# A change to a kernel

A Trainium2 kernel in raw Bass. Each change is traced through the code before it is run; then its result is given, and at the end why.

## The inputs

The reference program's inputs, by name, type and shape:

~~~text
x: float32 [8, 512, 512]
ctx_1024: float32 [8, 512, 512]
mask_BxS2_bk0: bool [8, 512]
L0_attn_w_qkv: float32 [512, 1536]
L0_attn_b_qkv: float32 [1536]
L0_attn_w_dense: float32 [512, 512]
L0_attn_b_dense: float32 [512]
L0_xattn_Wq: float32 [512, 512]
L0_xattn_bq: float32 [512]
L0_xattn_Wk: float32 [512, 512]
L0_xattn_bk: float32 [512]
L0_xattn_Wv: float32 [512, 512]
L0_xattn_bv: float32 [512]
L0_xattn_Wo: float32 [512, 512]
L0_xattn_bo: float32 [512]
L0_ffn_Wg: float32 [512, 8]
L0_ffn_bg: float32 [8]
L0_ffn_W1: float32 [8, 512, 512]
L0_ffn_b1: float32 [8, 512]
L0_ffn_W2: float32 [8, 512, 512]
L0_ffn_b2: float32 [8, 512]
~~~

## The kernel

This version passes the check below. Parts that the changes do not touch are left out, as marked.

~~~python
import concourse.bass as bass
from concourse import mybir
from collections import namedtuple
from contextlib import ExitStack
ALU = mybir.AluOpType
ACT = mybir.ActivationFunctionType
AX_X = mybir.AxisListType.X
F32 = mybir.dt.float32
F32R = mybir.dt.float32r
BF16 = mybir.dt.bfloat16
I32 = mybir.dt.int32
U8 = mybir.dt.uint8
P = 128
B, S, D = 8, 512, 512
H, HD = 16, 32
KT = D // P
NB = S // P
G, J = 4, 4
N_EXPERT = 8
DX = D + 4
# ... lines 21 to 27 stand in the diff
    LAYERS = 2
    NB_ALL = LAYERS * B
    NG = NB_ALL * G
    FIRST_CROSS = B * G
# ... lines 32 to 38 stand in the diff
        return 0 <= b < NB_ALL
    def crosses(b):
        return b >= B
    def is_cross(n):
        return n >= FIRST_CROSS
    def in_groups(n):
        return 0 <= n < NG
    def third(n):
        b, g = divmod(n, G)
        what, of, t = (("v", b, 3), ("wo", b - 1, 1), ("wo", b - 1, 3), ("v", b + 1, 1))[g]
        return (what, of, t) if in_batch(of) and (what, of) != ("wo", NB_ALL - 1) else None
    def fourth(n):
        b, g = divmod(n, G)
        what, of, t = (("wo", b - 1, 0), ("wo", b - 1, 2), ("v", b + 1, 0), ("v", b + 1, 2))[g]
# ... lines 53 to 59 left out
    def finished(n, q):
        if q == 0:
            return unit(n - 1, 3)
        return unit(n, {4: 0, 10: 1, 14: 2}[q]) if q in (4, 10, 14) else None
    def turned_aux(n, q):
        b, g = divmod(n, G)
        if g == 1 and in_batch(b + 1) and crosses(b + 1) and q in (6, 8, 10, 14):
            return ("c", b + 1, min((q - 6) // 2, 3))
        return None
    def turned_s(n, q):
# ... lines 70 to 81 stand in the diff
            return None
        at_step = ({(0, 13): 0, (0, 14): 1, (0, 15): 2, (1, 9): 3} if crosses(b + 1) else
# ... lines 84 to 92 left out
    def normalized(n, q):
        b, g = divmod(n, G)
        if g != 1 or not in_batch(b + 1):
            return None
# ... lines 97 to 126 stand in the diff
              False: ((("x", 3),), (("r", 0), ("r", 2)), (("r", 1), ("r", 3)), (("x", 0),), (("x", 1),), (("x", 2),))}
    load_q = {True: {("r", 0): (3, 4), ("x", 3): (1, 5), ("r", 3): (2, 2), ("c", 0): (3, 3), ("c", 2): (1, 7),
                     ("r", 1): (1, 11), ("c", 1): (3, 5), ("c", 3): (1, 9), ("r", 2): (1, 15),
# ... lines 130 to 136 stand in the diff
    for e in range(RING):
        seq = [(what, b - 1 if what == "r" else b + 1, t) for b in range(-1, NB_ALL + 1) for what, t in shares[crosses(b + 1)][e]]
# ... lines 139 to 145 left out
        for i, key in enumerate(seq):
# ... lines 147 to 151 left out
        for (what, t), (g, q) in load_q[crosses(b + 1)].items():
# ... lines 153 to 168 left out
    with ExitStack() as ctx:
        def sb(nm, shape, dt=F32):
            return ctx.enter_context(nc.sbuf_tensor(f"attn_{nm}", shape, dt))
        def ps(nm, shape):
            return ctx.enter_context(nc.psum_tensor(f"attn_{nm}", shape, F32))
        def sem(nm):
            return ctx.enter_context(nc.semaphore(f"attn_{nm}"))
        W = [sb("w_high", [P, KT, 4, D], F32R), sb("w_low", [P, KT, 4, D], F32R)]
        stack = sb("stack", [P, 2, 2, J, S], F32R)
        xT = [sb("xT_high", [P, KT, S], F32R), sb("xT_low", [P, KT, S], F32R)]
        cT = [sb("cT_high", [P, KT, S], F32R), sb("cT_low", [P, KT, S], F32R)]
        oT = [sb("oT_high", [P, ORING, S], F32R), sb("oT_low", [P, ORING, S], F32R)]
        V = sb("V", [P, VRING, D])
# ... lines 182 to 193 stand in the diff
        ln_const = sb("ln_const", [P, 3, 2])
# ... lines 195 to 202 stand in the diff
        raw_high, raw_done = sem("raw_high"), sem("raw_done")
        const_loaded, const_step = sem("const_loaded"), sem("const_step")
        mask_loaded, mask_ready, mask_stored = sem("mask_loaded"), sem("mask_ready"), sem("mask_stored")
        tri_ready, tri_stored, tri_loaded = sem("tri_ready"), sem("tri_stored"), sem("tri_loaded")
        swap_loaded, swap_high, swap_done = [sem(f"swap_loaded_{i}") for i in range(4)], sem("swap_high"), sem("swap_done")
        swap_copied = sem("swap_copied")
# ... lines 209 to 224 stand in the diff
        in_rows, mid_rows, out_rows, ctx_rows = [a.rearrange("b (t p) d -> b p t d", p=P) for a in (x_in, x_mid, x_out, ctx_in)]
# ... lines 226 to 234 stand in the diff
        N_CONST = 15
        N_STEP = 9
        def wait_unit(eng, u):
            eng.wait_ge(pj_full, unit_at[u] + 1)
        def unit_bank(u):
            return pj[:, bank_at[u][0]]
        def unit_taken(eng, u):
# ... lines 242 to 254 stand in the diff
            e, i = row_at[key]
            eng.wait_ge(rows_loaded[e], 16 * (i + 1))
        def stacked_by(m, j):
            return stacked_by_pool if is_cross(m) and j == POOL_HEAD else stacked[j]
        def wait_head(eng, m, j):
            mine = max(m - FIRST_CROSS, -1)
            masks = 2 * (mine // G) + min(mine % G, 1) + 1 if mine >= 0 else 0
# ... lines 262 to 268 stand in the diff
            return bias[:, int(is_cross(n)), which, n % G:n % G + 1]
        def source(what, b):
            return cT if what != "q" and crosses(b) else xT
        def wait_swap(eng, s, k, done):
            eng.wait_ge(done, swap_no[s, k] + 1)
        block = ctx.enter_context(nc.Block())
        def weight_views(i):
            src, to, of = weights[i]
            raw = raw_buffers[i]
            return src, raw, [to(W[h]) for h in range(2)], of(raw)
        N_SPLIT = 2 * KT + 1
        def split_views(i):
            if i == 2 * KT:
                _, _, to, of = weight_views(KT)
                return KT, to, of
            _, _, to, of = weight_views(i % KT)
            what = slice(0, 2) if i < KT else slice(2, 3)
# ... lines 286 to 299 left out
        def wait_to_stack(eng, m, j):
            unit_taken(eng, ("k", m))
            unit_taken(eng, ("q", m))
            if m >= 2:
                eng.wait_ge(st_full, Q * (m - 2) + J * (NB - 1) + j + 1)
        @block.sync
        def _(sp):
            def load_row(key):
                what, b, t = key
                old = row_before[key]
                if old:
# ... lines 311 to 317 stand in the diff
                if what == "tri":
                    sp.dma_start(row_block(key)[:, 0:S // 2], scratch_tri).then_inc(loaded, 16)
                elif what == "bias":
                    sp.dma_start(row_block(key), b_out.partition_broadcast(P)).then_inc(loaded, 16)
                elif what == "c":
                    sp.dma_start(row_block(key), ctx_rows[b - B][:, t]).then_inc(loaded, 16)
# ... lines 324 to 338 left out
            for i in range(len(weights)):
                src, raw, _, _ = weight_views(i)
                sp.dma_start(raw_dst(raw, src), src).then_inc(raw_loaded[i], 16)
            load_biases(nc, sp, bias, const_loaded)
            sp.wait_ge(tri_stored, 16)
            sp.dma_start(cT[1][:, 0, S // 2:S].bitcast(F32), scratch_tri).then_inc(tri_loaded, 16)
            for n, q in steps:
                m, j = n + 2, q - J * (NB - 1)
# ... lines 347 to 352 stand in the diff
                for key in load_at.get((n, q), ()):
                    if key not in early:
                        load_row(key)
                if q == 7 and 1 <= n <= 4:
                    sp.dma_start(scratch_w[n - 1], cross_weights[n - 1]).then_inc(swap_copied, 16)
# ... lines 358 to 368 left out
        def _(pool):
            pool.memset(tri_f32.bitcast(BF16), 0.0).then_inc(tri_ready, 1)
            pool.wait_ge(tri_ready, 1)
            pool.affine_select(out=tri_f32.bitcast(BF16), in_=tri_f32.bitcast(BF16), compare_op=ALU.is_ge, fill=LOWEST, base=S - P,
                               pattern=[[-1, S]], channel_multiplier=1).then_inc(tri_ready, 1)
# ... lines 374 to 380 stand in the diff
            pool.affine_select(out=ident[:], in_=ident[:], compare_op=ALU.not_equal, fill=1.0, base=0,
                               pattern=[[-1, P]], channel_multiplier=1).then_inc(const_step, 1)
            pool.dma_start(mask_u8.bitcast(I32), mask_in).then_inc(mask_loaded, 16)
            def layernorm_scale(b, half):
# ... lines 385 to 389 left out
                pool.wait_ge(ln_ready, 4 * i + 2)
                pool.tensor_tensor(nmr[:, c], mv[:, c, 0], rstd[:, c], ALU.mult).then_inc(ln_ready, 1)
                pool.wait_ge(ln_ready, 4 * i + 3)
                pool.tensor_tensor(nmr[:, c], nmr[:, c], ln_const[:, 2], ALU.mult).then_inc(ln_ready, 1)
            def mask_diagonal(n, kb, half):
                pool.wait_ge(exp_done, Q * n + J * kb + 2 * half + 2)
# ... lines 396 to 413 stand in the diff
                    pool.wait_ge(biased[t], 16 * b)
                to = (out_rows[b - B] if crosses(b) else mid_rows[b])[:, t]
                pool.dma_start(to, (b_out if crosses(b) else b_mid).partition_broadcast(P), accum_op=ALU.add).then_inc(biased[t], 16)
            for half in range(2):
# ... lines 418 to 424 stand in the diff
            pool.tensor_scalar(mask_f32, mask_u8, LOWEST, None, ALU.mult).then_inc(mask_ready, 1)
            pool.wait_ge(mask_ready, 1)
            pool.dma_start(scratch_mask, mask_f32).then_inc(mask_stored, 16)
            pool.wait_ge(mask_stored, 16)
            pool.sem_inc(const_step, 1)
            for n, q in steps:
                if q % J >= 2 and in_groups(n) and not is_cross(n):
                    mask_diagonal(n, q // J, q % J - 2)
# ... lines 433 to 441 stand in the diff
                if scaled(n, q):
                    layernorm_scale(*scaled(n, q))
        @block.scalar
        def _(act):
# ... lines 446 to 450 left out
            def normalize(b, t):
                to = row_block(("x", b, t))
                act.wait_ge(ln_ready, 4 * (2 * b + t // 2 + 1))
                act.activation(to, to, ACT.Identity, scale=rstd[:, t:t + 1], bias=nmr[:, t:t + 1]).then_inc(xn_ready, 1)
            def high_of_rows(key):
                what, b, t = key
# ... lines 457 to 459 left out
                to = (cT if what == "c" else xT)[0]
                act.copy(to[:, :, t * P:(t + 1) * P], turned_bank(key)).then_inc(high_done, 1)
            def high_of_qk(u):
                which, m = "qk".index(u[0]), u[1]
                if m >= 1 and u[0] == "k":
                    for j in range(J):
                        wait_head(act, m - 1, j)
# ... lines 467 to 511 stand in the diff
                act.copy(W[0][:, k, s], W[1][:, k, s].bitcast(F32)).then_inc(swap_high, 1)
            for t in range(NB):
                normalize(0, t)
            for n, q in steps:
# ... lines 516 to 520 left out
                    act.wait_ge(const_loaded, 16 * N_CONST)
                if (n, q) == (-1, 0):
# ... lines 523 to 553 stand in the diff
        def _(dve):
            def low_of_weights(i):
                dve.wait_ge(raw_high, i + 1)
                _, (high, low), raw = split_views(i)
                dve.tensor_tensor(low, raw, high.bitcast(F32), ALU.subtract).then_inc(raw_done, 1)
            def row_stats(b, t):
# ... lines 560 to 563 left out
                dve.bn_stats(stats[:, t], row_block(("x", b, t))).then_inc(ln_stats, 1)
                dve.wait_ge(ln_stats, 2 * i + 1)
                dve.bn_aggr(mv[:, t], stats[:, t]).then_inc(ln_stats, 1)
            def low_of_rows(key):
                what, b, t = key
                dve.wait_ge(high_done, hi_at[key] + 1)
# ... lines 570 to 578 stand in the diff
                dve.scalar_tensor_tensor(out=stage[:, 3 * which], in0=unit_bank(u), scalar=bias_of(m, which),
                                         in1=stage_f32[:, 1 + which], op0=ALU.add,
# ... lines 581 to 623 stand in the diff
                to = row_block(("r", LAST, t))
                wait_row(dve, ("r", LAST, t))
                wait_row(dve, BIAS_AT)
                dve.tensor_tensor(to, to, row_block(BIAS_AT), ALU.add).then_inc(last_biased, 1)
            def add_last_rows(t):
                to = row_block(("r", LAST, t))
# ... lines 630 to 632 left out
            def add_rows(u):
                _, b, t = u
                to = row_block(("r", b, t))
# ... lines 636 to 646 left out
            for n, q in steps:
                if (n, q) == (-3, 15):
                    low_of_weights(0)
                if (n, q) == (-2, 1):
                    for i in range(1, 2 * KT):
                        low_of_weights(i)
# ... lines 653 to 659 stand in the diff
                if n == FIRST_CROSS - 3:
                    for key in found[:1]:
# ... lines 662 to 664 left out
                        low_of_rows(t)
# ... lines 666 to 687 stand in the diff
                    row_stats(*measured(n, q))
                before = divmod(Q * n + q - 1, Q)
                if before in swap_at:
                    low_of_swap(*swap_at[before])
                if n == NG - 1 and q >= NB * (J - 1):
                    add_last_bias(q - NB * (J - 1))
            for t in range(NB):
# ... lines 695 to 723 stand in the diff
                if k == 0:
                    i, nth = bank_at[u]
                    if nth >= 1:
                        pe.wait_ge(pj_free[i], nth)
# ... lines 728 to 736 left out
                for i, (x, y) in enumerate(SPLIT):
# ... lines 738 to 745 left out
                    else:
                        _, b, t = u
                        if i == 0:
                            pe.wait_ge(oT_ready, G * b + k + 1)
                        op = pe.matmul(bank, oT[x][:, (G * b + k) % ORING, t * P:(t + 1) * P], W[y][:, k, 3],
                                       start=start, stop=stop)
                if k == KT - 1:
# ... lines 753 to 784 stand in the diff
                if not is_cross(n):
                    pe.wait_ge(masked, 2 * (NB * n + kb + 1))
                for j in range(J):
                    cols = slice((g * J + j) * HD, (g * J + j + 1) * HD)
# ... lines 789 to 810 stand in the diff
                for i, (x, y) in enumerate(SPLIT):
                    op = pe.matmul(last_bank[t], oT[x][:, (G * LAST + k) % ORING, t * P:(t + 1) * P], W[y][:, k, 3],
                                   start=k == 0 and i == 0, stop=k == KT - 1 and i == len(SPLIT) - 1)
                if k == KT - 1:
# ... lines 815 to 821 stand in the diff
                    scores_T(n, q // J, q % J)
                for key in found[:1]:
# ... lines 824 to 827 left out
                    chunk(u, k)
# ... lines 829 to 835 stand in the diff
                            turn(t)
                for key in found[1:]:
# ... lines 838 to 840 left out
                if q % J == 0:
# ... lines 842 to 849 stand in the diff
                last_chunk(t, KT - 1)
def expert_layer(nc, x_in, x_out, Wg, bg, W1, b1, W2, b2):
    N = B * S
    NT = N // P
    E = N_EXPERT
    TOK = 2 * P
    R = TOK // P
    RING, B2_RING = 4, 2
# ... lines 858 to 890 left out
    with ExitStack() as ctx:
        def sb(nm, shape, dt=F32):
            return ctx.enter_context(nc.sbuf_tensor(f"moe_{nm}", shape, dt))
        def ps(nm, shape):
            return ctx.enter_context(nc.psum_tensor(f"moe_{nm}", shape, F32))
        def sem(nm):
            return ctx.enter_context(nc.semaphore(f"moe_{nm}"))
# ... lines 898 to 902 left out
        rows = sb("rows", [P, RING, R, DX])
# ... lines 904 to 912 left out
        ident = sb("ident", [P, P])
# ... lines 914 to 917 left out
        def carve(flat):
            used = [0]
            def take(n, dt=F32):
                words = n if dt in (F32, I32) else (n + 1) // 2
                part = flat[:, used[0]:used[0] + words]
# ... lines 923 to 928 left out
        turned = [free[s // NB][:, (s % NB) * D:(s % NB + 1) * D] for s in range(2 * NB)]
# ... lines 930 to 950 left out
        ones = take(P)
# ... lines 952 to 962 left out
        top, first, total = take(NT), take(NT), take(NT)
# ... lines 964 to 979 left out
        py = ps("py", [P, R, D])
# ... lines 981 to 989 left out
        const_step, const_loaded = sem("const_step"), sem("const_loaded")
# ... lines 991 to 1213 left out
            def normalize(T):
                act.wait_ge(gathered[T.slot], T.landed + 16 * T.R)
                act.sem_inc(waited, 1)
                for r in range(T.R):
                    act.activation(xn[:, r], rows[:, T.slot, r, 0:D], ACT.Identity, scale=rows[:, T.slot, r, D + 1:D + 2],
                                   bias=rows[:, T.slot, r, D + 2:D + 3]).then_inc(normed, 1)
# ... lines 1220 to 1614 left out
def kernel(**inputs):
# ... lines 1616 to 1621 left out
    for name in _INS:
# ... lines 1623 to 1626 left out
        args.append(nc.dram_tensor(f"in_{name}_dram", a.shape, _mybir.dt.from_np(a.dtype), kind="ExternalInput").ap())
    args.append(nc.dram_tensor("out_0_dram", (B, S, D), _mybir.dt.float32, kind="ExternalOutput").ap())
# ... lines 1629 to 1631 left out
~~~

## The check

Each version is built for the chip and then run in the instruction-level simulator with its race detector on. The run must end, and the outputs must be finite and agree with the reference within bounds. A version can fail by a data race, a semaphore race, a deadlock, NaN or inf, wrong values, a read of memory that it has not written, or a refusal by the build. The simulator fills memory that was never written with NaN and refuses most reads of bytes that still belong to an earlier tile.

## Change 1, to the kernel above

~~~diff
--- before.py
+++ after.py
@@ -21,7 +21,8 @@
 EPS = 1e-5
 LOWEST = -(2.0 ** 100)
 SCALE = float(HD) ** -0.5
-ROW_MASK, ROW_MAX = 96, 97
+ROW_MASK, ROW_LSE = 96, 97
+LARGEST = 2.0 ** 127
 SPLIT = ((0, 0), (0, 1), (1, 0))
 def attention_layers(nc, x_in, x_mid, x_out, ctx_in, mask_in, scratch_mask, scratch_tri, scratch_w,
                      self_weights, cross_weights, load_biases, b_mid, b_out):
@@ -32,7 +33,8 @@
     Q = J * NB
     VRING, ORING = 5, 5
     POOL_HEAD = 3
-    N_SCORES = (2, 1, 1, 2, 1, 1, 2, 1, 1, 2, 1, 1, 0, 0, 0, 0)
+    N_SCORES = (2, 1, 1, 1, 1, 1, 2, 1, 2, 1, 1, 1, 0, 0, 0, 1)
+    AHEAD = 1
     CHUNKS = ((), (0, 1), (2,), (3,), (), (4,), (5,), (6,), (), (7,), (8,), (9,), (), (10, 11), (12, 13), (14, 15))
     steps = [(n, q) for n in range(-G, NG + G) for q in range(Q)]
     def in_batch(b):
@@ -70,12 +72,12 @@
         b, g = divmod(n, G)
         return ("x", b + 1, q - 12) if g == 1 and in_batch(b + 1) and q >= 12 else None
     def scores_of(n, q):
+        if q == Q - 1:
+            return [(n + 2, 0, i) for i in range(AHEAD)] if in_groups(n + 2) else []
         if not in_groups(n + 1):
             return []
-        first = sum(N_SCORES[:q])
+        first = AHEAD + sum(N_SCORES[:q])
         return [(n + 1, i // NB, i % NB) for i in range(first, first + N_SCORES[q])]
-    def adds_before(n):
-        return 6 * n
     def measured(n, q):
         b, g = divmod(n, G)
         if not in_batch(b + 1):
@@ -97,30 +99,32 @@
         t = ({3: 0, 4: 1, 12: 2, 13: 3} if crosses(b + 1) else {3: 0, 4: 1, 5: 2, 6: 3}).get(q)
         return None if t is None or b < 0 else (b + 1, t)
     banks = [[], []]
-    units, aux, s_seq, his = [], [], [], []
+    units, ring, score_seq, turned_seq, his = [], [], [], [], []
     for n, q in steps:
         for u, k in chunks_of(n, q):
             if k == 0:
                 units.append(u)
                 banks[u in (unit(n, 1), unit(n, 3))].append(u)
-        if turned_aux(n, q):
-            aux.append(turned_aux(n, q))
-        if q == 0 and in_groups(n - 1):
-            aux.append(("den", n - 1))
+        found, turned = scores_of(n, q), [t for t in (turned_aux(n, q), turned_s(n, q)) if t]
+        ring += found[:1]
+        if q == Q - 1:
+            ring += turned
         if q == 13 and in_groups(n + 1):
-            aux.append(("mT", n + 1))
-        s_seq += scores_of(n, q)[:1]
-        if turned_s(n, q):
-            s_seq.append(turned_s(n, q))
-        s_seq += scores_of(n, q)[1:]
+            ring.append(("mT", n + 1))
+        if q < Q - 1:
+            ring += turned
+        ring += found[1:]
+        score_seq += found
+        turned_seq += turned
         u = finished(n, q)
         if u and u[0] in ("k", "q"):
             his.append(u)
         his += [t for t in (turned_aux(n, q), turned_s(n, q)) if t]
     unit_at = {u: i for i, u in enumerate(units)}
     bank_at = {u: (i, k) for i in range(2) for k, u in enumerate(banks[i])}
-    aux_at = {key: i for i, key in enumerate(aux)}
-    s_at = {key: i for i, key in enumerate(s_seq)}
+    ring_at = {key: i for i, key in enumerate(ring)}
+    score_at = {key: i for i, key in enumerate(score_seq)}
+    turned_at = {key: i for i, key in enumerate(turned_seq)}
     hi_at = {key: i for i, key in enumerate(his)}
     shares = {True: ((("r", 0), ("x", 3), ("r", 3)), (("c", 0), ("c", 2), ("r", 1)), (("c", 1), ("c", 3), ("r", 2)),
                      (("x", 0),), (("x", 1),), (("x", 2),)),
@@ -130,7 +134,7 @@
                      ("x", 0): (3, 5), ("x", 1): (3, 5), ("x", 2): (3, 5)},
               False: {("x", 0): (3, 5), ("x", 1): (3, 5), ("x", 2): (3, 5), ("x", 3): (3, 5),
                       ("r", 0): (3, 6), ("r", 1): (0, 8), ("r", 2): (1, 8), ("r", 3): (2, 4)}}
-    RING = len(shares[True])
+    RING, BANKS = len(shares[True]), 3
     LAST, SPARE = NB_ALL - 1, RING - 2
     TRI_AT, BIAS_AT = ("tri", B + 1, 0), ("bias", LAST + 1, 0)
     row_at, row_before = {}, {}
@@ -182,12 +186,13 @@
         probs = sb("probs", [P, 3, J, S])
         rows = sb("rows", [P, RING, D])
         stage = sb("stage", [P, 4, S], F32R)
-        o_sb = sb("o_sb", [P, S])
-        rec = sb("rec", [P, S])
         ident = sb("ident", [P, P])
-        ones = sb("ones", [P, HD])
-        m_neg = sb("m_neg", [Q, P], F32R)
+        zero = sb("zero", [P, 1], BF16)
+        lse_rows = sb("lse_rows", [Q, 2, P], F32R)
         m_col = sb("m_col", [P, 2, Q])
+        sum_col = sb("sum_col", [P, 2, Q])
+        log_col = sb("log_col", [P, Q])
+        lse_col = sb("lse_col", [P, Q])
         bias = sb("bias", [P, LAYERS, 3, G])
         stats = sb("stats", [P, NB, 6])
         mv = sb("mv", [P, NB, 2])
@@ -195,8 +200,7 @@
         rstd = sb("rstd", [P, NB])
         nmr = sb("nmr", [P, NB])
         pj = ps("pj", [P, 2, S])
-        extra = ps("extra", [P, S])
-        sS = ps("sS", [P, 2, S])
+        sS = ps("sS", [P, BANKS, S])
         sT = ps("sT", [P, 2, S])
         o_ps = ps("o_ps", [P, S])
         raw_loaded = [sem(f"raw_loaded_{i}") for i in range(KT + 1)]
@@ -209,16 +213,14 @@
         masked = sem("masked")
         rows_loaded = [sem(f"rows_loaded_{i}") for i in range(RING)]
         stacked, stacked_by_pool = [sem(f"stacked_{j}") for j in range(J)], sem("stacked_by_pool")
-        max_ready, max_stacked = sem("max_ready"), sem("max_stacked")
+        measured_max, summed_row = sem("measured_max"), sem("summed_row")
+        logged, lse_ready, lse_split, lse_stacked = sem("logged"), sem("lse_ready"), sem("lse_split"), sem("lse_stacked")
         stored = [sem(f"stored_{t}") for t in range(NB)]
         ln_stats, ln_ready, xn_ready = sem("ln_stats"), sem("ln_ready"), sem("xn_ready")
         pj_full, pj_free, high_done = sem("pj_full"), [sem("pj_free_0"), sem("pj_free_1")], sem("high_done")
-        aux_full, aux_free = sem("aux_full"), sem("aux_free")
-        s_full, s_free = sem("s_full"), sem("s_free")
+        ring_full, turned_free = sem("ring_full"), sem("turned_free")
         st_full, exp_done, pv_done = sem("st_full"), sem("exp_done"), sem("pv_done")
-        added, inverse_done = sem("added"), sem("inverse_done")
-        refined, o_scaled = sem("refined"), sem("o_scaled")
-        o_copied, o_divided, oT_high, oT_ready = sem("o_copied"), sem("o_divided"), sem("oT_high"), sem("oT_ready")
+        oT_high, oT_ready = sem("oT_high"), sem("oT_ready")
         last_full = sem("last_full")
         summed, biased, last_biased = sem("summed"), [sem(f"biased_{t}") for t in range(NB)], sem("last_biased")
         stage_f32, stack_f32 = stage[:].bitcast(F32), stack[:].bitcast(F32)
@@ -226,9 +228,9 @@
         weights = self_weights()
         raw_flat = probs[:].rearrange("p i j s -> p (i j s)")
         raw_buffers = [raw_flat[:, 3 * D * k:3 * D * (k + 1)] for k in range(KT)] + [V[:, 1:VRING].rearrange("p t d -> p (t d)")]
-        mask_f32 = o_sb[0:B, :]
+        mask_f32 = rows[0:B, 2]
         mask_u8 = V[0:B, 0, 0:S // 4].bitcast(U8)
-        tri_f32 = rec[:, 0:S // 2]
+        tri_f32 = rows[:, 1, 0:S // 2]
         tri_at = [flat.bitcast(BF16) for flat in (cT[1][:, 0, S // 2:S], rows[:, RING - 1, 0:S // 2])]
         LAST_CHUNKS = {(NG - 1, q): (i % NB, i // NB) for i, q in enumerate((1, 2, 3, 4, 5, 6, 7, 8, 9, 11, 13, 15))}
         last_bank = [pj[:, 0], pj[:, 1], sS[:, 0], sS[:, 1]]
@@ -242,13 +244,22 @@
             i, k = bank_at[u]
             eng.wait_ge(pj_free[i], k + 1)
         def wait_turned(eng, key):
-            if key[0] == "c":
-                eng.wait_ge(aux_full, aux_at[key] + 1)
+            eng.wait_ge(ring_full, ring_at[key] + 1)
+        def bank_of(key):
+            return sS[:, ring_at[key] % BANKS]
+        def turned_bank(key):
+            return bank_of(key).rearrange("p (k s) -> p k s", k=KT)
+        def ring_taken(eng, key):
+            if key[0] == "mT":
+                eng.wait_ge(lse_split, 2 * key[1] + 2)
+            elif key[0] in ("x", "c"):
+                eng.wait_ge(turned_free, turned_at[key] + 1)
             else:
-                eng.wait_ge(s_full, s_at[key] + 1)
-        def turned_bank(key):
-            bank = extra[:] if key[0] == "c" else sS[:, s_at[key] % 2]
-            return bank.rearrange("p (k s) -> p k s", k=KT)
+                eng.wait_ge(summed_row, score_at[key] + 1)
+        def column(m, j, qb):
+            return slice(NB * j + qb, NB * j + qb + 1)
+        def width_of(m, qb):
+            return S if is_cross(m) else (qb + 1) * P
         def row_block(key):
             return rows[:, row_at[key][0]]
         def wait_row(eng, key):
@@ -262,7 +273,7 @@
             before = FIRST_CROSS if is_cross(m) and j == POOL_HEAD else 0
             eng.wait_ge(stacked_by(m, j), 16 * N_PIECE * (m + 1 - before) + 16 * masks)
         def tile_of(n, kb):
-            return probs[:, (2 * n + (0, 1, 2, 1)[kb]) % 3]
+            return probs[:, (NB * n + kb) % 3]
         def from_q(n, kb):
             return 0 if is_cross(n) else kb * P
         def bias_of(n, which):
@@ -311,7 +322,7 @@
                     if old[0] == "r":
                         sp.wait_ge(stored[old[2]], 16 * (old[1] + 1))
                     elif old[0] == "tri":
-                        sp.wait_ge(s_free, s_at[FIRST_CROSS - 1, J - 1, NB - 1] + 1)
+                        sp.wait_ge(measured_max, Q * FIRST_CROSS)
                     else:
                         wait_turned(sp, old)
                 loaded = rows_loaded[row_at[key][0]]
@@ -347,6 +358,11 @@
                 if j >= 0 and in_groups(m) and not (is_cross(m) and j == POOL_HEAD) and not (m == 0 and j % 2):
                     wait_to_stack(sp, m, j)
                     stack_head(sp, m, j)
+                if q == 14 and in_groups(n + 1):
+                    for part in range(2):
+                        sp.wait_ge(lse_split, 2 * (n + 1) + part + 1)
+                        sp.dma_start(stack_f32[ROW_LSE + part:ROW_LSE + part + 1, (n + 1) % 2, 0].rearrange("o j s -> o (j s)"),
+                                     lse_rows[:, part].bitcast(F32)).then_inc(lse_stacked, 16)
                 u = finished(n - 1, 14) if q == 2 else finished(n, 0) if q == 3 else None
                 if u and u[0] == "wo":
                     store_row(u[1], u[2])
@@ -374,7 +390,7 @@
             pool.wait_ge(tri_ready, 2)
             pool.dma_start(scratch_tri, tri_f32).then_inc(tri_stored, 16)
             pool.memset(ident[:], 0.0).then_inc(const_step, 1)
-            pool.memset(ones[:], -1.0).then_inc(const_step, 1)
+            pool.memset(zero[:], 0.0).then_inc(const_step, 1)
             for i, value in enumerate((EPS, -0.5, -1.0)):
                 pool.memset(ln_const[:, i], value).then_inc(const_step, 1)
             pool.wait_ge(const_step, 5)
@@ -396,18 +412,10 @@
                 diag = tile_of(n, kb)[:, 2 * half:2 * half + 2, kb * P:(kb + 1) * P]
                 pool.affine_select(out=diag, in_=diag, compare_op=ALU.is_ge, fill=0.0, base=0,
                                    pattern=[[0, 2], [1, P]], channel_multiplier=-1).then_inc(masked, 1)
-            def add_probs(n, kb, j0, j1):
-                q0, js = from_q(n, kb), slice(j0, j1)
-                pool.wait_ge(exp_done, Q * n + J * kb + j1)
-                pool.wait_ge(pv_done, NB * n + 1)
-                if not is_cross(n):
-                    pool.wait_ge(masked, 2 * (NB * n + kb) + (j1 + 1) // 2)
-                if kb == 2:
-                    pool.wait_ge(added, adds_before(n) + j1)
-                total = tile_of(n, 0)[:, js, q0:S]
-                pool.tensor_tensor(total, total, tile_of(n, kb)[:, js, q0:S], ALU.add).then_inc(added, 1)
-            adds_at = {False: {6: ((1, 0, 1),), 8: ((1, 1, 2),), 10: ((1, 2, 3),), 11: ((1, 3, 4),), 12: ((2, 0, 2), (2, 2, 4))},
-                       True: {8: ((1, 0, 1), (1, 1, 2), (1, 2, 3), (1, 3, 4)), 12: ((2, 0, 2), (2, 2, 4))}}
+            def normalize(b, t):
+                to = row_block(("x", b, t))
+                pool.wait_ge(ln_ready, 4 * (2 * b + t // 2 + 1))
+                pool.tensor_scalar(to, to, rstd[:, t:t + 1], nmr[:, t:t + 1], ALU.mult, ALU.add).then_inc(xn_ready, 1)
             def add_bias(b, t):
                 pool.wait_ge(stored[t], 16 * (b + 1))
                 if b >= 1:
@@ -418,7 +426,7 @@
                 layernorm_scale(0, half)
             pool.wait_ge(ln_ready, 8)
             pool.wait_ge(const_step, 6)
-            pool.memset(stack_f32[ROW_MASK:ROW_MAX + 1], 1.0).then_inc(const_step, 1)
+            pool.memset(stack_f32[ROW_MASK:ROW_LSE + 2], 1.0).then_inc(const_step, 1)
             pool.wait_ge(const_step, 7)
             pool.memset(stack_f32[ROW_MASK:ROW_MASK + 1, :, 1], 0.0).then_inc(const_step, 1)
             pool.wait_ge(mask_loaded, 16)
@@ -433,9 +441,8 @@
                 if q == Q - 1 and in_groups(n + 2) and is_cross(n + 2):
                     wait_to_stack(pool, n + 2, POOL_HEAD)
                     stack_head(pool, n + 2, POOL_HEAD)
-                if in_groups(n) and q in adds_at[is_cross(n)]:
-                    for part in adds_at[is_cross(n)][q]:
-                        add_probs(n, *part)
+                if normalized(n, q):
+                    normalize(*normalized(n, q))
                 u = finished(n - 1, 14) if q == 6 else finished(n, 0) if q == 7 else None
                 if u and u[0] == "wo" and u[1] != LAST:
                     add_bias(u[1], u[2])
@@ -467,45 +474,29 @@
                 wait_unit(act, u)
                 act.activation(stage[:, 1 + which], unit_bank(u), ACT.Identity,
                                bias=bias_of(m, which)).then_inc(high_done, 1)
-            def copy_v(u):
-                _, b, t = u
-                i = NB * b + t
-                if i >= VRING:
-                    old_b, old_t = divmod(i - VRING, NB)
-                    act.wait_ge(pv_done, NB * (G * old_b + G - 1) + old_t + 1)
-                wait_unit(act, u)
-                act.copy(V[:, i % VRING], unit_bank(u)).then_inc(pj_free[bank_at[u][0]], 1)
             def exponent(n, kb, j):
-                if kb == 0 and n >= 1 and j % 2 == 0:
-                    act.wait_ge(pv_done, NB * (n - 1) + 3)
-                    act.wait_ge(added, adds_before(n - 1) + J + j // 2 + 1)
-                if kb in (1, 2) and n >= 1 and j == 0:
-                    act.wait_ge(aux_full, aux_at["den", n - 1] + 1)
-                if kb == 3:
-                    act.wait_ge(pv_done, NB * n + 2)
-                    act.wait_ge(added, adds_before(n) + j + 1)
+                if j == 0 and NB * n + kb >= 3:
+                    act.wait_ge(pv_done, NB * n + kb - 2)
                 i = Q * n + J * kb + j
                 q0 = from_q(n, kb)
                 act.wait_ge(st_full, i + 1)
                 act.activation(tile_of(n, kb)[:, j, q0:S], sT[:, i % 2, q0:S], ACT.Exp, scale=SCALE).then_inc(exp_done, 1)
-            def copy_output(n):
+            def sum_row(key):
+                m, j, qb = key
+                act.wait_ge(measured_max, score_at[key] + 1)
+                at = bank_of(key)[:, 0:width_of(m, qb)]
+                act.activation(at, at, ACT.Exp, scale=-1.0, bias=m_col[:, m % 2, column(*key)],
+                               accum_out=sum_col[:, m % 2, column(*key)]).then_inc(summed_row, 1)
+            def log_of_sums(m):
+                act.wait_ge(summed_row, Q * (m + 1))
+                if m >= 1:
+                    act.wait_ge(lse_ready, m)
+                act.activation(log_col[:], sum_col[:, m % 2], ACT.Ln).then_inc(logged, 1)
+            def high_of_output(n):
                 act.wait_ge(pv_done, NB * (n + 1))
-                if n >= 1:
-                    act.wait_ge(oT_ready, n)
-                act.copy(o_sb[:], o_ps[:]).then_inc(o_copied, 1)
-            def log_of_sums(n):
-                act.wait_ge(aux_full, aux_at["den", n] + 1)
-                if n >= 1:
-                    act.wait_ge(o_divided, n)
-                act.activation(rec[:], extra[:], ACT.Ln, scale=-1.0).then_inc(inverse_done, 1)
-            def inverse_of_sums(n):
-                act.wait_ge(inverse_done, 2 * n + 1)
-                act.activation(rec[:], rec[:], ACT.Exp, scale=-1.0).then_inc(inverse_done, 1)
-            def high_of_output(n):
-                act.wait_ge(o_divided, n + 1)
                 if n >= ORING:
                     wait_unit(act, ("wo", (n - ORING) // G, NB - 1))
-                act.activation(oT[0][:, n % ORING], o_sb[:], ACT.Identity,
+                act.activation(oT[0][:, n % ORING], o_ps[:], ACT.Identity,
                                bias=bias_of(n, 2)).then_inc(oT_high, 1)
             def high_of_swap(s, k):
                 act.wait_ge(swap_loaded[s], 16)
@@ -523,31 +514,22 @@
                     act.wait_ge(const_step, N_STEP)
                     act.wait_ge(raw_done, N_SPLIT)
                 if q == 0 and in_groups(n - 1):
-                    copy_output(n - 1)
-                    log_of_sums(n - 1)
+                    high_of_output(n - 1)
                 if in_groups(n):
                     exponent(n, q // J, q % J)
-                if q == 0 and in_groups(n - 1):
-                    inverse_of_sums(n - 1)
                 u = finished(n, q)
                 if u and u[0] in ("k", "q"):
                     high_of_qk(u)
-                if u and u[0] == "v":
-                    copy_v(u)
-                if normalized(n, q):
-                    normalize(*normalized(n, q))
+                for key in scores_of(*((n, q - 1) if q else (n - 1, Q - 1))):
+                    sum_row(key)
+                if q == 12 and in_groups(n + 1):
+                    log_of_sums(n + 1)
                 for t in (turned_aux(n, q), turned_s(n, q)):
                     if t:
                         high_of_rows(t)
                 if n == -2 and q in (13, 15):
                     wait_to_stack(act, 0, q - 12)
                     stack_head(act, 0, q - 12)
-                if q == 14 and in_groups(n + 1):
-                    act.wait_ge(max_ready, n + 2)
-                    act.dma_start(stack_f32[ROW_MAX:ROW_MAX + 1, (n + 1) % 2, 0].rearrange("o j s -> o (j s)"),
-                                  m_neg[:].bitcast(F32)).then_inc(max_stacked, 16)
-                if q == (6 if n == NG - 1 else 14 if n % G == 2 else 12) and in_groups(n - 1):
-                    high_of_output(n - 1)
                 if (n, q) in swap_at:
                     high_of_swap(*swap_at[n, q])
         @block.vector
@@ -570,9 +552,9 @@
                 cols = slice(t * P, (t + 1) * P)
                 to = cT if what == "c" else xT
                 if key == ("c", B, 2):
-                    dve.wait_ge(s_free, s_at[FIRST_CROSS - 2, J - 1, NB - 1] + 1)
+                    dve.wait_ge(measured_max, Q * (FIRST_CROSS - 1))
                 dve.tensor_tensor(to[1][:, :, cols], turned_bank(key), to[0][:, :, cols].bitcast(F32),
-                                  ALU.subtract).then_inc(aux_free if what == "c" else s_free, 1)
+                                  ALU.subtract).then_inc(turned_free, 1)
             def low_of_qk(u):
                 which, m = "qk".index(u[0]), u[1]
                 dve.wait_ge(high_done, hi_at[u] + 1)
@@ -581,43 +563,42 @@
                                          op1=ALU.subtract).then_inc(pj_free[bank_at[u][0]], 1)
             def maximum(key):
                 m, j, qb = key
-                k = s_at[key]
-                dve.wait_ge(s_full, k + 1)
-                to = m_col[:, m % 2, NB * j + qb:NB * j + qb + 1]
+                wait_turned(dve, key)
+                width = width_of(m, qb)
+                at = bank_of(key)[:, 0:width]
                 if is_cross(m):
-                    dve.tensor_reduce(to, sS[:, k % 2], AX_X, ALU.max).then_inc(s_free, 1)
+                    mask = zero[:].broadcast_to([P, S])
                 else:
-                    width = (qb + 1) * P
-                    tri = tri_at[m == FIRST_CROSS - 1]
                     if m == FIRST_CROSS - 1:
                         wait_row(dve, TRI_AT)
-                    dve.tensor_tensor_reduce(sS[:, k % 2, 0:width], sS[:, k % 2, 0:width],
-                                             tri[:, S - P - qb * P:S - P - qb * P + width],
-                                             1.0, LOWEST, ALU.add, ALU.max, to).then_inc(s_free, 1)
-            def negate_max(m):
-                dve.wait_ge(aux_full, aux_at["mT", m] + 1)
+                    mask = tri_at[m == FIRST_CROSS - 1][:, S - P - qb * P:S - P - qb * P + width]
+                dve.tensor_tensor_reduce(at, at, mask, -SCALE, LARGEST, ALU.add, ALU.min,
+                                         m_col[:, m % 2, column(*key)]).then_inc(measured_max, 1)
+            def lse(m):
+                dve.wait_ge(logged, m + 1)
                 if m >= 1:
-                    dve.wait_ge(max_stacked, 16 * m)
-                dve.tensor_scalar(m_neg[:], extra[0:Q, 0:P], -1.0, None, ALU.mult).then_inc(max_ready, 1)
-                dve.wait_ge(max_ready, m + 1)
-                dve.sem_inc(aux_free, 1)
-            def residual_of_inverse(n):
-                dve.wait_ge(inverse_done, 2 * n + 2)
-                dve.tensor_tensor(extra[:], extra[:], rec[:], ALU.mult).then_inc(refined, 1)
-            def divide(n):
-                dve.wait_ge(o_copied, n + 1)
-                dve.wait_ge(inverse_done, 2 * n + 2)
-                dve.tensor_tensor(o_sb[:], o_sb[:], rec[:], ALU.mult).then_inc(o_scaled, 1)
-            def refine(n):
-                dve.wait_ge(refined, n + 1)
-                dve.wait_ge(o_scaled, n + 1)
-                dve.scalar_tensor_tensor(out=o_sb[:], in0=extra[:], scalar=2.0, in1=o_sb[:], op0=ALU.add,
-                                         op1=ALU.mult).then_inc(o_divided, 1)
-                dve.wait_ge(o_divided, n + 1)
-                dve.sem_inc(aux_free, 1)
+                    dve.wait_ge(ring_full, ring_at["mT", m - 1] + 1)
+                dve.tensor_tensor(lse_col[:], m_col[:, m % 2], log_col[:], ALU.subtract).then_inc(lse_ready, 1)
+            def split_lse(m):
+                wait_turned(dve, ("mT", m))
+                if m >= 1:
+                    dve.wait_ge(lse_stacked, 2 * 16 * m)
+                at = bank_of(("mT", m))[0:Q, 0:P]
+                dve.tensor_scalar(lse_rows[:, 0], at, 1.0 / SCALE, None, ALU.mult).then_inc(lse_split, 1)
+                dve.wait_ge(lse_split, 2 * m + 1)
+                dve.scalar_tensor_tensor(out=lse_rows[:, 1], in0=at, scalar=1.0 / SCALE, in1=lse_rows[:, 0].bitcast(F32),
+                                         op0=ALU.mult, op1=ALU.subtract).then_inc(lse_split, 1)
+            def copy_v(u):
+                _, b, t = u
+                i = NB * b + t
+                if i >= VRING:
+                    old_b, old_t = divmod(i - VRING, NB)
+                    dve.wait_ge(pv_done, NB * (G * old_b + G - 1) + old_t + 1)
+                wait_unit(dve, u)
+                dve.tensor_copy(V[:, i % VRING], unit_bank(u)).then_inc(pj_free[bank_at[u][0]], 1)
             def low_of_output(n):
                 dve.wait_ge(oT_high, n + 1)
-                dve.scalar_tensor_tensor(out=oT[1][:, n % ORING], in0=o_sb[:], scalar=bias_of(n, 2),
+                dve.scalar_tensor_tensor(out=oT[1][:, n % ORING], in0=o_ps[:], scalar=bias_of(n, 2),
                                          in1=oT[0][:, n % ORING].bitcast(F32), op0=ALU.add,
                                          op1=ALU.subtract).then_inc(oT_ready, 1)
             def add_last_bias(t):
@@ -653,7 +634,7 @@
                     dve.wait_ge(const_loaded, 16 * N_CONST)
                 if (n, q) == (-2, 12):
                     low_of_weights(2 * KT)
-                if (n, q) == (-1, 0):
+                if (n, q) == (-2, Q - 1):
                     dve.wait_ge(tri_loaded, 16)
                 found = scores_of(n, q)
                 before = (n, q - 1) if q else (n - 1, Q - 1)
@@ -666,22 +647,20 @@
                 if n != FIRST_CROSS - 3:
                     for key in found[:1]:
                         maximum(key)
-                if q == 2 and in_groups(n - 1):
-                    divide(n - 1)
-                if q == 3 and in_groups(n - 1):
-                    residual_of_inverse(n - 1)
-                if q == 4 and in_groups(n - 1):
-                    refine(n - 1)
+                if q == 1 and in_groups(n - 1):
+                    low_of_output(n - 1)
+                if q == 13 and in_groups(n + 1):
+                    lse(n + 1)
+                u = finished(n, q - 1) if q else None
+                if u and u[0] in ("k", "q"):
+                    low_of_qk(u)
+                if q == 14 and in_groups(n + 1):
+                    split_lse(n + 1)
                 u = finished(n, q)
                 if u and u[0] == "wo":
                     add_rows(u)
-                u = finished(n, q - 1) if q else None
-                if u and u[0] in ("k", "q"):
-                    low_of_qk(u)
-                if q == 13 and in_groups(n + 1):
-                    negate_max(n + 1)
-                if q == (7 if n == NG - 1 else 15 if n % G == 2 else 13) and in_groups(n - 1):
-                    low_of_output(n - 1)
+                if u and u[0] == "v":
+                    copy_v(u)
                 for key in found[1:]:
                     maximum(key)
                 if measured(n, q):
@@ -695,29 +674,22 @@
                 add_last_rows(t)
         @block.tensor
         def _(pe):
-            def begin_aux(key):
-                if aux_at[key] >= 1:
-                    pe.wait_ge(aux_free, aux_at[key])
-            def begin_scores(key):
-                if s_at[key] >= 2:
-                    pe.wait_ge(s_free, s_at[key] - 1)
+            def begin(key):
+                if ring_at[key] >= BANKS:
+                    ring_taken(pe, ring[ring_at[key] - BANKS])
             def turn(key):
                 what, b, t = key
+                begin(key)
                 if what == "c":
-                    begin_aux(key)
                     wait_row(pe, key)
                 else:
-                    begin_scores(key)
                     pe.wait_ge(xn_ready, NB * b + t + 1)
                 src, to = row_block(key), turned_bank(key)
                 for k in range(KT):
                     op = pe.transpose(to[:, k], src[:, k * P:(k + 1) * P], ident[:])
-                op.then_inc(aux_full if what == "c" else s_full, 1)
+                op.then_inc(ring_full, 1)
             def wait_rows_split(what, b):
-                if what == "c":
-                    pe.wait_ge(aux_free, aux_at["c", b, NB - 1] + 1)
-                else:
-                    pe.wait_ge(s_free, s_at["x", b, NB - 1] + 1)
+                pe.wait_ge(turned_free, turned_at[what, b, NB - 1] + 1)
             def chunk(u, k):
                 what = u[0]
                 bank = unit_bank(u)
@@ -753,32 +725,31 @@
                     op.then_inc(pj_full, 1)
             def scores(key):
                 m, j, qb = key
-                k = s_at[key]
                 if qb == 0:
                     wait_head(pe, m, j)
-                begin_scores(key)
+                begin(key)
                 width = S if is_cross(m) else max((qb + 1) * P, 2 * P)
-                pe.matmul(sS[:, k % 2, 0:width], stack[0:ROW_MAX, m % 2, 0, j, qb * P:(qb + 1) * P],
-                          stack[0:ROW_MAX, m % 2, 1, j, 0:width], start=True, stop=True).then_inc(s_full, 1)
-            def max_rows(m):
+                pe.matmul(bank_of(key)[:, 0:width], stack[0:ROW_LSE, m % 2, 0, j, qb * P:(qb + 1) * P],
+                          stack[0:ROW_LSE, m % 2, 1, j, 0:width], start=True, stop=True).then_inc(ring_full, 1)
+            def lse_row(m):
                 key = ("mT", m)
-                begin_aux(key)
-                pe.wait_ge(s_free, s_at[m, J - 1, NB - 1] + 1)
-                pe.transpose(extra[0:Q, 0:P], m_col[:, m % 2], ident[:]).then_inc(aux_full, 1)
+                begin(key)
+                pe.wait_ge(lse_ready, m + 1)
+                pe.transpose(bank_of(key)[0:Q, 0:P], lse_col[:], ident[:]).then_inc(ring_full, 1)
             def scores_T(n, kb, j):
                 i = Q * n + J * kb + j
                 if kb == 0 and j == 0:
-                    pe.wait_ge(max_stacked, 16 * (n + 1))
+                    pe.wait_ge(lse_stacked, 2 * 16 * (n + 1))
                 if i >= 2:
                     pe.wait_ge(exp_done, i - 1)
                 q0 = 0 if is_cross(n) else min(kb * P, S - 2 * P)
-                pe.matmul(sT[:, i % 2, q0:S], stack[0:ROW_MAX + 1, n % 2, 1, j, kb * P:(kb + 1) * P],
-                          stack[0:ROW_MAX + 1, n % 2, 0, j, q0:S], start=True, stop=True).then_inc(st_full, 1)
+                pe.matmul(sT[:, i % 2, q0:S], stack[0:ROW_LSE + 2, n % 2, 1, j, kb * P:(kb + 1) * P],
+                          stack[0:ROW_LSE + 2, n % 2, 0, j, q0:S], start=True, stop=True).then_inc(st_full, 1)
             def weighted_values(n, kb):
                 b, g = divmod(n, G)
                 q0 = from_q(n, kb)
                 if kb == 0 and n >= 1:
-                    pe.wait_ge(o_copied, n)
+                    pe.wait_ge(oT_ready, n)
                 if g == 0:
                     unit_taken(pe, ("v", b, kb))
                 pe.wait_ge(exp_done, Q * n + J * (kb + 1))
@@ -789,22 +760,13 @@
                     op = pe.matmul(o_ps[HD * j:HD * (j + 1), q0:S], V[:, (NB * b + kb) % VRING, cols],
                                    tile_of(n, kb)[:, j, q0:S], start=kb == 0, stop=kb == NB - 1)
                 op.then_inc(pv_done, 1)
-            def sums(n):
-                begin_aux(("den", n))
-                pe.wait_ge(added, adds_before(n + 1))
-                q0 = from_q(n, NB - 1)
-                for j in range(J):
-                    pe.matmul(extra[HD * j:HD * (j + 1), :], ones[:], tile_of(n, 0)[:, j], start=True, stop=False)
-                for j in range(J):
-                    op = pe.matmul(extra[HD * j:HD * (j + 1), q0:S], ones[:], tile_of(n, NB - 1)[:, j, q0:S],
-                                   start=False, stop=True)
-                op.then_inc(aux_full, 1)
             def last_chunk(t, k):
                 if k == 0:
                     if t < 2:
                         pe.wait_ge(pj_free[t], len(banks[t]))
                     else:
-                        pe.wait_ge(s_free, len(s_seq))
+                        for key in ring[-BANKS:]:
+                            ring_taken(pe, key)
                     wait_swap(pe, 3, KT - 1, swap_done)
                 if t == 0:
                     pe.wait_ge(oT_ready, G * LAST + k + 1)
@@ -815,7 +777,7 @@
                     op.then_inc(last_full, 1)
             pe.wait_ge(const_step, 6)
             for n, q in steps:
-                if (n, q) == (-1, 0):
+                if (n, q) == (-2, Q - 1):
                     pe.wait_ge(const_step, 8)
                 found, parts = scores_of(n, q), chunks_of(n, q)
                 if in_groups(n) and q:
@@ -829,7 +791,7 @@
                 if (n, q) in LAST_CHUNKS:
                     last_chunk(*LAST_CHUNKS[n, q])
                 if q == 13 and in_groups(n + 1):
-                    max_rows(n + 1)
+                    lse_row(n + 1)
                 if q < Q - 1:
                     for t in (turned_aux(n, q), turned_s(n, q)):
                         if t:
@@ -842,8 +804,6 @@
                     of, kb = (n, q // J - 1) if q else (n - 1, NB - 1)
                     if in_groups(of):
                         weighted_values(of, kb)
-                        if q == 0:
-                            sums(of)
                 if in_groups(n) and q == 0:
                     scores_T(n, 0, 0)
             for t in range(NB):
~~~

### Trace

1. The diff in order.
   - Constants: `ROW_MAX` becomes `ROW_LSE` = 97, plus `LARGEST`.
   - `N_SCORES` and `AHEAD = 1` are new, and `scores_of` starts a group's scores one step earlier.
   - `aux` and `s_seq` merge into `ring` over `BANKS = 3`.
   - Buffers: `o_sb`, `rec`, `ones`, `m_neg` go. `zero`, `lse_rows`, `sum_col`, `log_col`, `lse_col` come. `extra` goes and `sS` has 3 banks.
   - Semaphores are replaced by `ring_full`, `turned_free`, `measured_max`, `summed_row`, `logged`, `lse_*`.
   - `mask_f32` and `tri_f32` move into `rows` slots 2 and 1.
   - SP issues two lse DMAs.
   - Pool loses `add_probs` and gains `normalize`.
   - ACT gets `sum_row`, `log_of_sums`, and an earlier `high_of_output`.
   - DVE gets the scaled minimum, `lse`, `split_lse`, `copy_v`.
   - PE gets `begin`, `lse_row`, one more stack row, and loses `sums`.

2. PSUM space: `pj` 2, `sS` 3, `sT` 2, `o_ps` 1, so 8 banks of 2 KiB. This fills the 16 KiB per partition that the Trainium skill's PSUM page gives. It fits.

3. Algebra. `at` becomes -SCALE*(s+mask), and `m_col` is its minimum, -SCALE*max. `sum_row` forms exp(-at + m_col) = exp(SCALE*(s-max)), and masked entries give 0. `lse_col` = m_col - log(sum) = -lse. Divided by SCALE and split into two f32r rows, it enters `scores_T` through rows 97 and 98. The memset of `ROW_MASK:ROW_LSE + 2` writes 96..98, so the K side carries ones in rows 97 and 98. Exp yields normalized probabilities, and dropping the division is consistent.

4. Are the constants counted correctly? `const_step` gets ident 1, zero 2, ln_const 5, select 6, memsets 7 and 8, and `sem_inc` 9. `N_STEP = 9` agrees.

5. Can the moved scratch be overwritten? `tri_f32` in slot 1 is stored before SP passes `sp.wait_ge(tri_stored, 16)`. Slots 1 and 2 hold only `r` rows in self batches, loaded much later. ACT's wait for `N_STEP` at (-1,0) precedes all exponents and so orders the mask store too.

6. lse DMAs. For m, SP waits `2*m+1` and `2*m+2`, and PE waits `32*(m+1)`, the full sum of both. DVE waits `32*m` before rewriting `lse_rows`. No partial count is used.

7. Score counts. The new tuple's entries 0..14 sum to 15, plus one ahead makes 16. The last score is at q=11, its `sum_row` at q=12, the log at q=12, `lse` and `lse_row` at q=13, and `split_lse` at q=14. This chain runs forward. The tri reader limit `Q * (FIRST_CROSS - 1)` counts groups 0..FIRST_CROSS-2. At n=FIRST_CROSS-3, q=11, DVE issues the last such maximum before the low part, as the special branch at that n suggests; part of those lines is left out.

8. `probs` tiles: `(4n+kb) % 3` recycles the tile used three weighted sums earlier, and `pv_done >= 4n+kb-2` covers it. `o_ps` is read by ACT and DVE, and PE waits `oT_ready` n. Both readers are covered.

9. Now the ring order with no turns near a group edge: q=13 gives mT, q=15 gives K0 = (n+2,0,0), and q=0 of the next step group gives K1 and K2. K2's predecessor three back is mT, taken by `split_lse` at q=14. This passes.

10. Does a turn at q=15 change that? `turned_s` has `(0, 15): 2` for crossing batches, and the code distinguishes `if q == Q - 1: ring += turned`. The lookup's group offset is left out, but q=15 is explicit. Whatever the group, the ring reads mT, x0 (q=13), x1 (q=14), K0, x2 (q=15), K1, K2 (next q=0, since `N_SCORES[0]` is 2). Taking K0 as index i, x2 is i+1, K1 is i+2, K2 is i+3. So `begin(K2)` calls `ring_taken(pe, K0)`, which is `summed_row >= score_at[K0] + 1`.

11. Who raises it? ACT runs `sum_row(K0)` at the step with q=0, from `scores_of(n - 1, Q - 1)`. In ACT's order that step first does `high_of_output(n - 1)`, waiting `pv_done >= NB * n`, then `exponent(n, 0, 0)`, waiting `st_full >= Q*n + 1`, and only then `sum_row`.

12. Who raises those? PE at q=0: `if in_groups(n) and q` skips scores_T, `found[:1]` issues K1, and `for key in found[1:]` comes to K2. Only after it come `if q % J == 0` with `weighted_values(n - 1, 3)`, giving the fourth `pv_done`, and `scores_T(n, 0, 0)`. Neither has been issued while PE sits in `begin(K2)`.

13. Numbers, if the offset is g=0: n=28, q=15 gives K0=(30,0,0), score index 480. At n=29, q=0, K2=(30,0,2) waits `summed_row >= 481`. ACT waits `pv_done >= 116`, while PE has completed 115. A g=2 offset shifts n by two, and K0 becomes (32,0,0), waiting 513, with the same cycle.

14. Could another step break the cycle? ACT has no other place for `sum_row`. For q>=1 PE issues `scores_T` first, so those steps are safe; only q=0 puts it last. K1 waits on x1, whose low part DVE makes at q=15, so K1 itself proceeds. The bodies after both `found` loops are partly left out, but their loop headers precede the `weighted_values` block in printed order.

15. Weighing. Arithmetic, space and the other handshakes close. The cycle is PE at K2 -> `summed_row` of K0 -> ACT behind `pv_done` and `st_full` -> PE instructions after K2. It does not depend on timing. The remaining doubt is the left-out body of the `found[1:]` loop. The forecast is a deadlock at the first crossing batch's q=15 turn.

Verdict before the run: it deadlocks (chance of passing: 15 in 100).

### Result

The version failed with a data race.

~~~text
RaceCondition: Single-core race (core 0)
WRITE(attn_V) without proper synchronization with prior op READ(attn_V) which is Pool instruction #26, but this WRITE is only synchronized with Pool instructions through #25.
Prior Instruction I-2277 :  PL TensorScalarPtr wait:S[attn_mask_loaded]>=16 out=[dt.float32@attn_rows_set+1024:[[3072, 8], [1, 512]]] in=[dt.uint8@attn_V_set:[[10240, 8], [1, 512]], -1267650600228229400000000000000] op0=AluOpType.mult reverse0=False op1=AluOpType.bypass reverse1=False apply_transpose=False is_tensor_scalar_addr=False is_scalar_tensor_tensor=False is_tensor_tensor_scan=False negate_second_output=False  update:S[attn_mask_ready]++1
Current Instruction I-9186 : DVE TensorCopy wait:S[attn_pj_full]>=3 out=[dt.float32@attn_V_set:[[2560, 128], [1, 512]]] in=[dt.float32@attn_pj_set+512:[[1024, 128], [1, 512]]]  update:S[attn_pj_free_1]++1
~~~

## Trying a fix

The message sets Pool #26, the `mask_u8` to `mask_f32` `tensor_scalar`, against DVE's `copy_v` into `V` slot 0. `mask_u8` lies in that slot. DVE is ordered only through Pool #25. `copy_v` ran on ACT, whose `act.wait_ge(const_step, N_STEP)` at (-1, 0) covered the read; the change moved it to DVE without that wait. DVE needs the ninth `const_step` before its first `copy_v`. Of the reads of slots 1 to 4, `raw_high` covers ACT's.

Steps 11 and 12 also hold. The printed `turned_s` turns x3 at q=15 whenever g is 1, so from n=1 the ring reads K0, x3, K1, K2. K2 at q=0 waits for K0's `summed_row`, behind PE work after K2. Moving K2 to q=1 ends that cycle.

~~~diff
--- before.py
+++ after.py
@@ -34,5 +34,5 @@
     VRING, ORING = 5, 5
     POOL_HEAD = 3
-    N_SCORES = (2, 1, 1, 1, 1, 1, 2, 1, 2, 1, 1, 1, 0, 0, 0, 1)
+    N_SCORES = (1, 2, 1, 1, 1, 1, 2, 1, 2, 1, 1, 1, 0, 0, 0, 1)
     AHEAD = 1
     CHUNKS = ((), (0, 1), (2,), (3,), (), (4,), (5,), (6,), (), (7,), (8,), (9,), (), (10, 11), (12, 13), (14, 15))
@@ -637,4 +637,5 @@
                 if (n, q) == (-2, Q - 1):
                     dve.wait_ge(tri_loaded, 16)
+                    dve.wait_ge(const_step, N_STEP)
                 found = scores_of(n, q)
                 before = (n, q - 1) if q else (n - 1, Q - 1)
~~~

Pool raises the ninth `const_step` after the mask conversion and store, so DVE's copy follows the read. Pool needs only the first layernorm statistics from DVE, likely made well before (-2, 15). Entries 0 to 14 still sum to 15, and the running sums from q=1 on are unchanged. K2 at q=1 finds `scores_T(n, 0, 0)` and the fourth weighted sum issued. The main risk is a further fault in left-out load or layernorm steps, which the early stop hid. Chance of passing: 70 in 100.

The patched version deadlocked.

~~~text
DeadlockException: Deadlock detected!
simulate(): machine quiescent with 23 timeline(s) still parked — deadlock:
  core 0 I-14289: parked on DeviceAcquire { device: Engine { engine: PE, component: WAIT_STAGE }, role: OTHER, parts: DeviceParts { mask: 65535, mode: 0 } }
  core 0 I-14289: parked on SemWait { wait: SyncWait { sync_type: semaphore, id: 135, ant_name: Some("attn_summed_row"), wait_mode: sem_ge_imm, wait_value: Some(113), wait_reg: None }, receive_overhead_ns: 29 }
  core 0 I-14292: parked on DeviceAcquire { device: Engine { engine: PE, component: WAIT_STAGE }, role: OTHER, parts: DeviceParts { mask: 65535, mode: 0 } }
  core 0 I-2429: parked on SemWait { wait: SyncWait { sync_type: semaphore, id: 154, ant_name: Some("attn_exp_done"), wait_mode: sem_ge_imm, wait_value: Some(98), wait_reg: None }, receive_overhead_ns: 35 }
[cut]
~~~

### A second try, on top of the first

The `V` race is gone and a second deadlock that it hid now shows; the rest of the message is cut. PE waits `summed_row` 113, K0 of group 7, at (6, 1). Pool waits `exp_done` 98 in group 6. ACT's own line is not shown. At (6, 0) it calls `high_of_output(5)`; 5 reaches `ORING`, so it waits for unit ("wo", 0, 3). `third(6)` gives that unit, and its chunks come at q=10 to 13, behind PE's wait. The old kernel copied `o_ps` at q=0 and split the copy at q=14 there; the change splits from `o_ps` at q=0. The repair must free `o_ps` early and write `oT` late. One `o_sb` costs 2048 bytes; a sixth slot costs 4096.

~~~diff
--- before.py
+++ after.py
@@ -188,4 +188,5 @@
         stage = sb("stage", [P, 4, S], F32R)
         ident = sb("ident", [P, P])
+        o_sb = sb("o_sb", [P, S])
         zero = sb("zero", [P, 1], BF16)
         lse_rows = sb("lse_rows", [Q, 2, P], F32R)
@@ -221,5 +222,5 @@
         ring_full, turned_free = sem("ring_full"), sem("turned_free")
         st_full, exp_done, pv_done = sem("st_full"), sem("exp_done"), sem("pv_done")
-        oT_high, oT_ready = sem("oT_high"), sem("oT_ready")
+        o_copied, oT_high, oT_ready = sem("o_copied"), sem("oT_high"), sem("oT_ready")
         last_full = sem("last_full")
         summed, biased, last_biased = sem("summed"), [sem(f"biased_{t}") for t in range(NB)], sem("last_biased")
@@ -493,9 +494,14 @@
                     act.wait_ge(lse_ready, m)
                 act.activation(log_col[:], sum_col[:, m % 2], ACT.Ln).then_inc(logged, 1)
+            def copy_output(n):
+                act.wait_ge(pv_done, NB * (n + 1))
+                if n >= 1:
+                    act.wait_ge(oT_ready, n)
+                act.copy(o_sb[:], o_ps[:]).then_inc(o_copied, 1)
             def high_of_output(n):
-                act.wait_ge(pv_done, NB * (n + 1))
+                act.wait_ge(o_copied, n + 1)
                 if n >= ORING:
                     wait_unit(act, ("wo", (n - ORING) // G, NB - 1))
-                act.activation(oT[0][:, n % ORING], o_ps[:], ACT.Identity,
+                act.activation(oT[0][:, n % ORING], o_sb[:], ACT.Identity,
                                bias=bias_of(n, 2)).then_inc(oT_high, 1)
             def high_of_swap(s, k):
@@ -515,5 +521,5 @@
                     act.wait_ge(raw_done, N_SPLIT)
                 if q == 0 and in_groups(n - 1):
-                    high_of_output(n - 1)
+                    copy_output(n - 1)
                 if in_groups(n):
                     exponent(n, q // J, q % J)
@@ -531,4 +537,6 @@
                     wait_to_stack(act, 0, q - 12)
                     stack_head(act, 0, q - 12)
+                if q == (6 if n == NG - 1 else 14 if n % G == 2 else 12) and in_groups(n - 1):
+                    high_of_output(n - 1)
                 if (n, q) in swap_at:
                     high_of_swap(*swap_at[n, q])
@@ -599,5 +607,5 @@
             def low_of_output(n):
                 dve.wait_ge(oT_high, n + 1)
-                dve.scalar_tensor_tensor(out=oT[1][:, n % ORING], in0=o_ps[:], scalar=bias_of(n, 2),
+                dve.scalar_tensor_tensor(out=oT[1][:, n % ORING], in0=o_sb[:], scalar=bias_of(n, 2),
                                          in1=oT[0][:, n % ORING].bitcast(F32), op0=ALU.add,
                                          op1=ALU.subtract).then_inc(oT_ready, 1)
@@ -649,5 +657,5 @@
                     for key in found[:1]:
                         maximum(key)
-                if q == 1 and in_groups(n - 1):
+                if q == (7 if n == NG - 1 else 15 if n % G == 2 else 13) and in_groups(n - 1):
                     low_of_output(n - 1)
                 if q == 13 and in_groups(n + 1):
@@ -751,5 +759,5 @@
                 q0 = from_q(n, kb)
                 if kb == 0 and n >= 1:
-                    pe.wait_ge(oT_ready, n)
+                    pe.wait_ge(o_copied, n)
                 if g == 0:
                     unit_taken(pe, ("v", b, kb))
~~~

ACT's copy at q=0 needs only the weighted sums and the previous `oT_ready`, so `o_ps` is free by q=4. The split at q=14 for groups with remainder 2 follows PE's q=13 chunks, as in the old kernel. `o_sb` takes back 2048 of the bytes that `rec` and `o_sb` gave up, so space should hold. The remaining risk is a later fault in the cross layer or in left-out load steps. Chance of passing: 72 in 100.

The patched version passed the check.

The run confirms that all hunks together pass, though not on a chip. On top of the first patch, the second removed the deadlock that the run had shown; the `N_SCORES` hunk had no run of its own. The patch cures the faults. It gives up the direct read of `o_ps` and the early split. The ninth `const_step` also covers the mask store, which V slot 0 does not need. That `raw_high` covers ACT's read of slots 1 to 4, that Pool needs only the statistics from DVE, and that the chunks of ("wo", 0, 3) come at q=10 to 13 each rest in part on left-out bodies. The second try says that the repair "must" write `oT` late, which is too strict: by the code, a sixth `oT` slot would also have cleared the wait at q=0, if space for its 4096 bytes were first freed in other buffers.

## Why change 1 failed

A read or a write that moves to another engine keeps only the waits that the new engine has passed, itself or through other engines. The Trainium skill's overview page says that engines run in parallel and that unsynchronized access to the same memory is a hazard. Before the change, `act.wait_ge(const_step, N_STEP)` at (-1, 0) preceded the scalar engine's `copy_v`; the ninth increment follows Pool's waits on `mask_ready` and `mask_stored`. On a chip the V write could replace mask bytes before Pool reads them and give a wrong mask, depending on timing; not run.

The deadlock has its own rule: an in-order engine may not wait for work that another engine issues only after a release that stands later in the waiting engine's own order. `high_of_output` keeps its wait for the old reader of the `oT` slot. At q=14 that reader had been issued; at q=0 it had not, and the exponents and `sum_row` queue behind the wait. The copy through `o_sb` used to keep the two deadlines apart.

The trace in hindsight. Step 5 cleared the early scratch with "ACT's wait for `N_STEP` at (-1,0) precedes all exponents". It asked only about the `rows` buffers, never about `mask_u8` in V slot 0. Step 1 had listed `copy_v` on DVE, but no step asked which waits the old engine had already passed.

Step 1 also listed an earlier `high_of_output`, and step 8 cleared it by looking at the readers of `o_ps`. It did not look at the wait under `if n >= ORING`, whose unit comes late in the same group. Step 15 is therefore false where it says that "the other handshakes close". Step 11 lists only `pv_done` for `high_of_output`, and step 14 is false where it calls the steps with q>=1 safe: in the second run PE stood at (6, 1), with ACT behind the wait that step 11 leaves out.

The cycle in steps 10 to 14 has the right shape but the wrong place. The table that step 10 cites, `at_step`, belongs to `measured`. The printed `turned_s` turns x0 to x3 at q=12 to 15 where g is 1, in self batches too. So neither offset of step 13 arises, and K1 waits on x2, not on step 14's x1. The first case is n=1: K0 is (3, 0, 0), score index 48, and K2 at (2, 0) waits for 49, while ACT needs `pv_done` 8 with 7 issued. That still comes after the first V write, so the race was met first. No run met this cycle; the patched version avoids it by issuing K2 at q=1.

To carry over. When a read or a write moves to another engine, list the waits the old engine's stream had already passed before it, one-time startup waits included. Then check, for every alias of the buffer, which of them the new engine still needs; an alias here is a mask staged in V. When a step moves earlier, check that each wait inside it can still be met by then.
